# Windowed cross-attention block followed by a gated recurrent feed-forward over batches

A Trainium2 kernel in raw Bass, and a series of changes to it. Each change is traced through the code, then its result is given.

A Python scheduler builds one list, `steps`, slot by slot, and every engine's block walks that list in order and runs the bodies of the kinds it handles. One slot is one group of `HPG` = 4 heads of one 128-row tile; a 512-column PSUM tile holds a row of `D` and of `T`, so `G` and `TT` are 4, `SENT` is 9, `FIRST_CELL` 19, `OWN_BANKS` 20 and `FIRST_TWO` 36. Attention steps (`score`, `exp`, `recip`, `turn`, `value`, `proj`) are interleaved with the gate products that `cells` places from slot 19 on, and the products of one batch need the transposed, normalised rows of all its tiles. SP loads keys, values and rows by DMA, PE multiplies in split high and low parts, ACT evaluates `Tanh` and rounds, DVE and GPSIMD do the elementwise work. All order between engines comes from semaphores whose thresholds are mostly counted from the index of the step.

## The inputs

The reference program's inputs, by name, type and shape:

~~~text
x: float32 [8, 512, 512]
ctx_1024: float32 [8, 512, 512]
L0_xattn_W_proj: float32 [512, 512]
L0_xattn_b_proj: float32 [512]
L0_ffn_wf: float32 [512, 512]
L0_ffn_uf: float32 [512, 512]
L0_ffn_bf: float32 [512]
L0_ffn_wi: float32 [512, 512]
L0_ffn_ui: float32 [512, 512]
L0_ffn_bi: float32 [512]
L0_ffn_wc: float32 [512, 512]
L0_ffn_uc: float32 [512, 512]
L0_ffn_bc: float32 [512]
L0_ffn_wo: float32 [512, 512]
L0_ffn_uo: float32 [512, 512]
L0_ffn_bo: float32 [512]
L0_ffn_in_c: float32 [512]
~~~

## The kernel

This version passes the check below. Parts that the changes do not touch are left out, as marked.

~~~python
from contextlib import ExitStack
import concourse.bass as bass
from concourse import mybir
F32 = mybir.dt.float32
F32R = mybir.dt.float32r
ALU = mybir.AluOpType
ACT = mybir.ActivationFunctionType
P = 128
HEAD = 32
HPG = P // HEAD
WINDOW = 64
KEYS = P + 2 * WINDOW
EPS = 1e-5
NEG = -3.0e38
DMA = 16
def bass_xattn_ffn(nc, x, x_t, ctx_rows, ctx_t, w_proj, b_proj, w_gates, u_gates, biases, w_out, u_out, b_out, in_c,
                   out, x1_dram, x2_dram, x2t_dram, recip_dram):
    B, T, D = x.shape
    TT = T // P
    G = D // P
    SCALE = float(HEAD) ** -0.5
    NG = 3
    UNITS = NG * G
    TILES = B * TT
    SLOTS = TILES * G
    ALL_UNITS = B * UNITS
    KSTEPS = 2 * G
    KEY0 = [max(P * t - WINDOW, 0) for t in range(TT)]
    SEEN = [min(P * (t + 1) + WINDOW, T) - KEY0[t] for t in range(TT)]
    MASK0 = [WINDOW + KEY0[t] - (P * t - WINDOW) for t in range(TT)]
    MASKW = KEYS + 2 * WINDOW
    HALF_SEES = [[slice(max(P * t + WINDOW * (a - 1), 0) - KEY0[t], min(P * t + WINDOW * (a + 2), T) - KEY0[t])
                  for a in range(2)] for t in range(TT)]
    OWN0 = [P * t - KEY0[t] for t in range(TT)]
    BLK = 32
    SIDES = []
# ... lines 37 to 42 left out
    SIDE_Q = [slice(WINDOW if t == 0 else 0, WINDOW if t == TT - 1 else P) for t in range(TT)]
    FIRST_CELL = G * TT + 3
    OWN_BANKS = FIRST_CELL + 1
    WHOLE = OWN_BANKS // G
    SENT = 2 * TT + 1
    FIRST_TWO = G * SENT
    TURNED_X = SENT + 2
    XR = 4
    PAIR = 2
    MOVED = [j for j in range(SENT - 1, TILES) if j % TT < TT - 1]
    def moved(n):
        return sum(j < n for j in MOVED)
    def moves_landed(n):
        return DMA * (P // BLK) * moved(n)
    def by_tensor(n):
        return n - moved(n)
    def split_by(n):
        return max([j + 1 for j in range(n) if j not in MOVED], default=0)
    chunks = [(gt, u, k) for gt in range(NG) for u in (1, 0) for k in range(0, G, PAIR)]
    NCH = len(chunks)
    cell_order = [(u, k) for u in range(2) for k in range(G)]
    cell_order += [(u, G + k) for u in range(2) for k in range(G)]
    cell_order += [(u, k) for u in range(2, UNITS - 1) for k in range(KSTEPS)]
    cell_order += [(UNITS - 1, G + k) for k in range(G)] + [(UNITS - 1, k) for k in range(G)]
    state_read = max(j for j, (_, part) in enumerate(cell_order) if part >= G)
    orders = [[(u, k) for u in range(UNITS) for k in range(G)]] + [cell_order] * (B - 1)
    first_of = [{u: min(j for j, (v, _) in enumerate(o) if v == u) for u in range(UNITS)} for o in orders]
    last_of = [{u: max(j for j, (v, _) in enumerate(o) if v == u) for u in range(UNITS)} for o in orders]
    products = [(b, j) for b in range(B) for j in range(len(orders[b]))]
    PER_SLOT = [len(o) // (TT * G) for o in orders]
    def v_loads(i):
        if G * i >= OWN_BANKS:
            return 1 + (i % TT > 0) + (i % TT < TT - 1)
        return 2
    steps = []
    cells_done = 0
    gates_due = []
    renewals = []
    late = []
    def cells(n):
        nonlocal cells_done
        for b, j in products[cells_done:cells_done + n]:
            u, _ = orders[b][j]
            steps.append(("cell", (b, j)))
            if j == last_of[b][u]:
                steps.append(("gate", UNITS * b + u))
                gates_due.append((cells_done + products[cells_done:].index((b, j)), ("blend", UNITS * b + u)))
            if b > 0 and j == state_read:
                renewals.extend(("state", G * b + m) for m in range(G - 1))
        cells_done += min(n, len(products) - cells_done)
    def gates(ago=0):
        steps.extend(late)
        late.clear()
        while gates_due and cells_done - gates_due[0][0] > ago:
            _, (kind, unit) = gates_due.pop(0)
            steps.append((kind, unit))
            b, u = unit // UNITS, unit % UNITS
            if u == UNITS - 1 or (b == 0 and u % NG == NG - 1):
                late.append(("state", G * b + u // NG))
    def renew():
        steps.extend(renewals)
        renewals.clear()
    def tile_steps(kind, i):
        if 0 <= i < TILES:
            steps.append((kind, i))
# ... lines 108 to 111 left out
    SPLIT_AT = {1: [0], 2: [1], G: [2, 3], 2 * G: [4, 5, 6], 3 * G: [7, 8, 9], 4 * G: [10, 11]}
    LOAD_AT = {0: [0, 1, 2], 1: [3], G - 1: [4], G: [5], G + 2: [6], G + 3: [7], 2 * G + 2: [8], 2 * G + 3: [9],
               3 * G: [10], 3 * G + 1: [11]}
    STATE_CHUNKS = [max(c for c in range(NCH) if chunks[c][:2] == (gt, 1)) for gt in range(NG)]
    row_at = {G + 1: 0, 3 * G + 1: 1, 4 * G + 1: 2}
    n = 0
    while cells_done < len(products):
# ... lines 119 to 197 left out
        if s == 1 and early:
            tile_steps("resid", i - 1)
        if n - 1 in row_at:
            steps.append(("column", row_at[n - 1]))
        if n < SLOTS:
            steps.append(("turn", n))
        if s == 1 and early:
            tile_steps("stat2", i - 1)
            steps.extend(("rest", c) for c in SPLIT_AT.get(n - 1, [])[1:2])
        if s == 3 and early:
            tile_steps("ln1", i + 2)
        if early and n not in row_at:
            steps.append(("exp", n + 1))
        elif not early:
            cells(2)
            if s > 0:
                tile_steps((None, "query", "turn2", "spread")[s], (None, i + 1, i - 1, i)[s])
        if n + 2 < SLOTS:
            steps.append(("score", n + 2))
        if s == 1:
            tile_steps("ln2b", i - 1)
        if s == 3 and i >= WHOLE:
            tile_steps("mult", i)
        if early:
            tile_steps(("proj", "query", "turn2", "spread")[s], (i - 1, i + 1, i - 1, i)[s])
        elif n + 1 < SLOTS:
            steps.append(("exp", n + 1))
        if s == 1:
            tile_steps("query_out", i + 1)
        if n in row_at:
            steps.append(("exp", n + 1))
        if n < SLOTS:
            steps.append(("value", n))
        if n in row_at:
            steps.append(("row", row_at[n]))
        gates()
        if n - 1 in row_at:
            steps.append(("column_sum", row_at[n - 1]))
        if s == 2:
            steps.extend(("rest", c) for c in SPLIT_AT.get(n - 2, [])[2:3])
        if n + 1 < SLOTS:
            steps.append(("recip", n + 1))
            if n + 1 >= OWN_BANKS:
                steps.append(("sides", n + 1))
        if s == 0:
            tile_steps("ln1b", i + 1)
            steps.extend(("rest", c) for c in SPLIT_AT.get(n, [])[0:1])
            tile_steps("bias", i + 1)
            if not early:
                tile_steps("proj", i - 1)
                tile_steps("resid", i - 1)
                tile_steps("stat2", i - 1)
            if i + 2 <= SENT:
                tile_steps("load_k", i + 2)
            tile_steps("load_v", i + 1) if i > 0 else None
        if s == 2:
            tile_steps("load_x", i + 3)
            if not early:
                tile_steps("ln1", i + 2)
        if s == 3 and early:
            tile_steps("mult", i)
        if s == 3 and i >= WHOLE:
            tile_steps("halves", i)
        if n == FIRST_TWO - 1:
            steps += [("exp", n + 2), ("recip", n + 2), ("sides", n + 2)]
            tile_steps("ln1b", i + 2)
            tile_steps("bias", i + 2)
        if FIRST_CELL <= n < FIRST_CELL + 2:
            steps.append(("split_proj", PAIR * (n - FIRST_CELL)))
        steps.extend(("split", c) for c in SPLIT_AT.get(n, []))
        if 0 < n < G:
            steps.extend(("rest", c) for c in SPLIT_AT.get(n, []))
        if n == 0:
            steps.append(("half_bias", 0))
            steps.append(("halve_c0", 0))
        if n >= FIRST_CELL:
            cells(PER_SLOT[min((n - FIRST_CELL) // (TT * G), B - 1)] - 2)
        renew()
        n += 1
        if n == SLOTS + G:
            steps.append(("load_out", 0))
    gates()
    renew()
    gates()
    RING = 8
    items = [(B - 1, 0), (B - 2, 0), (B - 1, 1)] + [("base", t) for t in range(TT)]
    items += [(B - 1, t) for t in range(2, TT)] + [(B - 2, t) for t in range(1, TT)]
    FIRST_BASE = items.index(("base", 0))
    items += [(b, t) for b in range(B - 3, -1, -1) for t in range(TT)]
    emptied = [j for j, it in enumerate(items) if it[0] == "base"] + [j for j, it in enumerate(items) if it[0] != "base"]
    empty_at = {j: r for r, j in enumerate(emptied)}
    outs = [items[j] for j in emptied[TT:]]
    X1_RING = 4 + 2 * G
    HALF = D // 2
    H_RING = 6
    with ExitStack() as ctx:
        def sb(name, shape, dt):
            return ctx.enter_context(nc.sbuf_tensor(name, shape, dt))
        def pb(name):
            return ctx.enter_context(nc.psum_tensor(name, [P, 512], F32))
        def sem(name):
            return ctx.enter_context(nc.semaphore(name))
        gate_w = sb("gate_w", [P, NG, 2, 2, G, D], F32R)
        state = sb("state", [P, G, T], F32)
        with nc.sbuf_tensor("early_w", [P, 2 * G, D], F32) as early_w:
            raw_w = [early_w[:, k:k + PAIR, :] for k in range(0, 2 * G, PAIR)]
        RAW = len(raw_w)
# ... lines 305 to 334 left out
        MEAN, RSTD = HPG * G, HPG * G + 6
# ... lines 336 to 398 left out
            x2t_home[b] = gate_w[:, 1 + r // 2, r % 2]
        x2t_home[1] = x2t_home[B - 1]
        x2t_home[0] = x2t_home[B - 2]
        ps_turn = [ps_g[0] if n < OWN_BANKS else ps_a[n % 2 if n >= FIRST_TWO else 0] for n in range(SLOTS)]
        sides_t = keys[:, 1].rearrange("p g k -> p (g k)").rearrange("p (h q) -> p h q", q=P)
        own_home = [probs_t[:, 0:HPG] if n < FIRST_TWO or n % 2 == 0 else probs_t[:, HPG:2 * HPG] for n in range(SLOTS)]
        side_home = [sides_t[:, HPG * (n % 2):HPG * (n % 2) + HPG] if n >= FIRST_TWO else probs_t[:, HPG:2 * HPG]
                     for n in range(SLOTS)]
        score_at = [KEYS * (n % 2) if n >= FIRST_TWO + 2 else 0 for n in range(SLOTS)]
        key_home = [(i + 1) % 2 if i < SENT else 0 for i in range(TILES)]
        ps_ring = ps_a + [ps_v, ps_m] + ps_g
        block = ctx.enter_context(nc.Block())
        def need(eng, s, n):
            if n > 0:
                eng.wait_ge(s, n)
        @block.sync
        def _(sp):
            x_rows = x.rearrange("b (t p) n -> (b t) p n", p=P)
            x1_rows = x1_dram.rearrange("b (t p) n -> (b t) p n", p=P)
# ... lines 418 to 420 left out
            def load_x1(first, last):
                for o in range(first, last):
                    b, t = outs[o]
                    sp.dma_start(x1_ring[o % X1_RING], x1_rows[TT * b + t]).then_inc(x1_in[o % X1_RING], DMA)
            for kind, i in steps:
                b, t = (i // TT, i % TT) if isinstance(i, int) else (0, 0)
                if kind == "load_x":
                    need(sp, x1_out[i % XR], DMA * (i // XR))
                    need(sp, x2_done, i - XR + 1)
                    sp.dma_start(xr[:, i % XR, :], x_rows[i]).then_inc(x_in[i % XR], DMA)
                if kind == "load_k":
                    need(sp, scored, G * (i if i > SENT else i - 1))
                    sp.dma_start(keys[:, key_home[i], :, 0:SEEN[t]], k_cols[b, :, :, KEY0[t]:KEY0[t] + SEEN[t]])\
                      .then_inc(k_in[key_home[i]], DMA)
                if kind == "load_v":
                    need(sp, valued, G * (i - 1))
                    own = P * t if G * i >= OWN_BANKS else KEY0[t]
                    sp.dma_start(values[:, i % 2, 0], ctx_rows[b, own:own + P, :]).then_inc(v_in[i % 2], DMA)
                    if G * i < OWN_BANKS:
                        sp.dma_start(values[0:SEEN[t] - P, i % 2, 1], ctx_rows[b, own + P:own + SEEN[t], :])\
                          .then_inc(v_in[i % 2], DMA)
# ... lines 442 to 469 left out
                if kind == "send":
# ... lines 471 to 474 left out
                    sp.wait_ge(recip_sent, DMA * (sent + 1))
                    sp.wait_ge(spread, SENT)
                    sp.wait_ge(attn_split, i - WHOLE)
                    rows = recip_dram[i, 0:HPG * G, :].rearrange("(h g) q -> h (g q)", h=HPG)
                    sp.dma_start(recip_row, rows.unsqueeze(1).to_broadcast([HPG, HEAD, D])).then_inc(recip_in, DMA)
                if kind == "norm_rows":
                    sp.wait_ge(recip_sent, DMA * (i - SENT + 1))
                    sp.wait_ge(x2_turned, by_tensor(i))
                    need(sp, x2_sent, DMA * moved(i))
                    sp.wait_ge(q_ready, i + 2)
                    for a, row in enumerate((MEAN + 2 * (i % 2), RSTD + i % 2)):
                        sp.dma_start(norm_rows[:, a, :], recip_dram[i, row, :].partition_broadcast(P))                          .then_inc(norm_in, DMA)
                if kind == "load_q":
                    sp.wait_ge(scored, G * i)
                    sp.dma_start(queries[:, :, :], x_cols[b, :, :, t * P:(t + 1) * P]).then_inc(xt_in, DMA)
                if kind == ("keep_x2t" if i in MOVED else "turn2") and b < B - 2:
# ... lines 491 to 493 left out
                if kind == "load_out":
                    sp.wait_ge(scored, SLOTS)
                    sp.wait_ge(valued, SLOTS)
                    sp.dma_start(raw_wo, w_out.rearrange("(k p) n -> p k n", p=P)).then_inc(raw_in, DMA)
                    sp.dma_start(raw_uo, u_out.rearrange("(k p) n -> p k n", p=P)).then_inc(raw_in, DMA)
                    sp.wait_ge(xr_ready, TILES)
                    sp.dma_start(bp_row[:, :], b_out.partition_broadcast(P)).then_inc(bo_in, DMA)
                    sp.wait_ge(turned, SLOTS)
                    sp.wait_ge(turned_b, SLOTS)
                    for r in range(XR):
                        sp.wait_ge(x1_out[r], DMA * (TILES // XR))
                    load_x1(0, 4)
            def reload(b):
                for part in range(2):
                    sp.dma_start(x2t_home[b][:, part].bitcast(F32), x2t_dram[b, :, part]).then_inc(x2t_in[b], DMA)
# ... lines 509 to 536 left out
            for r in range(H_RING):
                sp.wait_ge(stored[r], DMA * (len(range(r, len(outs), H_RING)) + (r == last % H_RING)))
        @block.gpsimd
        def _(pool):
            pool.memset(ident[:, :], 0.0).then_inc(consts, 1)
            pool.memset(mask[:, :], 0.0).then_inc(consts, 1)
            pool.memset(half[:, :], -0.5).then_inc(consts, 1)
            pool.wait_ge(consts, 3)
            pool.affine_select(out=ident[:, :], in_=ident[:, :], compare_op=ALU.not_equal, fill=1.0,
                               base=0, pattern=[[-1, P]], channel_multiplier=1).then_inc(consts, 1)
            pool.affine_select(out=mask[:, :], in_=mask[:, :], compare_op=ALU.is_ge, fill=NEG,
                               base=-WINDOW, pattern=[[1, MASKW]], channel_multiplier=-1).then_inc(consts, 1)
            pool.wait_ge(consts, 5)
            pool.affine_select(out=mask[:, :], in_=mask[:, :], compare_op=ALU.is_ge, fill=NEG,
                               base=3 * WINDOW, pattern=[[-1, MASKW]], channel_multiplier=1).then_inc(consts, 1)
            for kind, i in steps:
                if kind == "ln1":
                    pool.wait_ge(var1, i + 1)
                    pool.tensor_tensor(rs1[:, i % 2:i % 2 + 1], ve1[:, i % 2:i % 2 + 1], half[:, :], ALU.pow)\
                        .then_inc(rstd1, 1)
                if kind == "bias":
                    if i < TURNED_X:
                        pool.wait_ge(ln1, i + 1)
                    else:
                        pool.wait_ge(stat1, i + 1)
                    if i == 0:
                        pool.wait_ge(bp_in, DMA)
                    pool.tensor_tensor(xr[:, i % XR, :], xr[:, i % XR, :], bp_row[:, :], ALU.add).then_inc(xr_ready, 1)
                if kind == "rest":
                    gt, u, k0 = chunks[i]
                    for k in range(k0, k0 + PAIR):
                        pool.wait_ge(w_hi, PAIR * i + k - k0 + 1)
                        pool.tensor_tensor(gate_w[:, gt, u, 1, k, :], raw_w[i % RAW][:, k - k0, :],
                                           gate_w[:, gt, u, 0, k, :].bitcast(F32), ALU.subtract).then_inc(w_lo, 1)
                if kind == "split_proj":
                    for k in range(i, i + PAIR):
                        pool.wait_ge(wp_hi, k + 1)
                        pool.tensor_tensor(proj_w[:, 1, k, :], wp[:, k, :], proj_w[:, 0, k, :].bitcast(F32),
                                           ALU.subtract).then_inc(wp_lo, 1)
                if kind == "halves":
                    pool.wait_ge(attn_round, i - WHOLE + 1)
                    need(pool, projected, i)
                    pool.tensor_tensor(attn_lo[:, :, :], attn if i < SENT else recip[:, :, :], attn_hi[:, :, :].bitcast(F32), ALU.subtract)\
                        .then_inc(attn_split, 1)
                if kind == "recip" and i < G * SENT:
                    pool.wait_ge(inverted, i + 1)
                    need(pool, spread, i // G)
                    pool.tensor_copy(recip[:, i % G, :].rearrange("p (h d) -> p h d", h=HPG),
                                     inv_rows[:, :, i % G].unsqueeze(2).to_broadcast([P, HPG, HEAD]))\
                        .then_inc(inv, 1)
                if kind == "stat2":
                    pool.wait_ge(var2, i + 1)
                    pool.tensor_tensor(rs2[:, i % 2:i % 2 + 1], ve2[:, i % 2:i % 2 + 1], half[:, :], ALU.pow)\
                        .then_inc(rstd2, 1)
            for o in range(len(outs) - 1):
                pool.wait_ge(tanhed, o + 1)
                pool.wait_ge(x1_in[o % X1_RING], DMA * (o // X1_RING + 1))
                row = h_ring[o % H_RING]
                pool.tensor_tensor(row, row, x1_ring[o % X1_RING], ALU.add).then_inc(summed, 1)
        @block.tensor
        def _(pe):
            def product(ps, lhs, rhs, start, stop):
                pe.matmul(ps, lhs[0], rhs[0], start=start, stop=False)
                pe.matmul(ps, lhs[0], rhs[1], start=False, stop=False)
                return pe.matmul(ps, lhs[1], rhs[0], start=False, stop=stop)
            def keep_busy(times):
                for _ in range(times):
                    pe.transpose(ps_v[:, 0:P], ident[:, :], ident[:, :])
            pe.wait_ge(consts, 4)
            keep_busy(16)
            for kind, i in steps:
# ... lines 608 to 707 left out
                if kind == "proj":
# ... lines 709 to 715 left out
                    else:
                        pe.wait_ge(wp_lo, G)
                        pe.wait_ge(attn_split, i - WHOLE + 1)
                        if i + 1 >= SENT:
                            pe.wait_ge(q_ready, min(i + 2, TURNED_X))
                        for k in range(G):
                            mm = product(ps_m[:, :], (attn_hi[:, k, :], attn_lo[:, k, :]),
# ... lines 723 to 731 left out
                if kind == "cell":
# ... lines 733 to 735 left out
                    if j == 0:
                        pe.wait_ge(w_lo, PAIR * NCH)
                        pe.wait_ge(turned_a, OWN_BANKS)
                        pe.wait_ge(turned_b, OWN_BANKS)
                        pe.wait_ge(x2_lo, TT * (b + 1))
                    if j == first_of[b][u]:
# ... lines 742 to 749 left out
                    mm = product(ps_g[u % 2][:, :], (w[:, 0, :], w[:, 1, :]), moving, j == first_of[b][u], j == last_of[b][u])
                    if j == last_of[b][u]:
                        mm.then_inc(gate_sum, 1)
                    if b > 0 and j == state_read:
                        mm.then_inc(state_used, 1)
            for j, (b, t) in enumerate(items):
                ps = ps_ring[j % RING]
                if j == 0:
                    pe.wait_ge(out_lo, G)
                if j == FIRST_BASE:
                    pe.wait_ge(out_lo, 2 * G)
                    pe.wait_ge(c_lo, G * B)
                if j == RING - 2:
                    pe.wait_ge(gated, ALL_UNITS)
                if j >= RING:
                    pe.wait_ge(emptied_ps, empty_at[j - RING] + 1)
                if b != "base" and b < B - 2:
                    pe.wait_ge(x2t_in[b], 2 * DMA)
                cols = slice(t * P, (t + 1) * P)
# ... lines 769 to 787 left out
        def _(act):
            act.dma_start(c0[:, :], in_c).then_inc(c_in, DMA)
            act.dma_start(bp_row[:, :], b_proj.partition_broadcast(P)).then_inc(bp_in, DMA)
            for gt in range(NG):
                act.dma_start(bias[:, gt, :], biases[gt]).then_inc(const_in, DMA)
            for kind, i in steps:
                if kind == "query_out":
# ... lines 795 to 817 left out
                if kind == "halves":
                    act.wait_ge(attn_t, i + 1)
                    need(act, projected, i)
                    act.activation(attn_hi[:, :, :], attn if i < SENT else recip[:, :, :], ACT.Copy).then_inc(attn_round, 1)
                if kind == "split_proj":
                    if i == 0:
# ... lines 824 to 840 left out
                    gt, u, k0 = chunks[i]
                    act.wait_ge(w_in[i], DMA)
                    for k in range(k0, k0 + PAIR):
                        act.activation(gate_w[:, gt, u, 0, k, :], raw_w[i % RAW][:, k - k0, :], ACT.Copy)\
                           .then_inc(w_hi, 1)
                if kind == "gate":
                    b, m, gt = i // UNITS, i % UNITS // NG, i % NG
                    act.wait_ge(gate_sum, i + 1)
                    if b == 0:
                        act.wait_ge(biased, gt + 1)
                    if gt == 2:
                        act.wait_ge(in_gate, G * b + m + 1)
                    else:
                        need(act, cell, G * b + m)
                    act.activation(gate[:, min(gt, 1), :], ps_g[i % 2][:, :], ACT.Tanh,
                                   bias=(first_bias if b == 0 else bias)[:, gt, m:m + 1],
                                   scale=1.0 if gt == 0 else 0.5).then_inc(gated, 1)
                    if i == ALL_UNITS - 3:
                        act.wait_ge(raw_in, 2 * DMA)
# ... lines 860 to 862 left out
                if kind == "state":
                    b, m = i // G, i % G
                    need(act, state_used, b)
                    act.wait_ge(cell, i + 1)
                    act.activation(state_hi[:, m, :], state[:, m, :], ACT.Copy, scale=0.5).then_inc(c_hi, 1)
            for o in range(len(outs) - 1):
                row = h_ring[o % H_RING]
                act.wait_ge(emptied_ps, TT + o + 1)
                act.activation(row, row, ACT.Tanh).then_inc(tanhed, 1)
            o = len(outs) - 1
            for c in range(2):
                row = h_ring[o % H_RING][:, HALF * c:HALF * (c + 1)]
                act.wait_ge(emptied_ps, TT + o + c + 1)
                act.activation(row, row, ACT.Tanh).then_inc(tanhed, 1)
        @block.vector
        def _(dve):
# ... lines 879 to 882 left out
            for kind, i in steps:
                if kind == "ln1":
# ... lines 885 to 890 left out
                    need(dve, rstd1, i - 1)
                    dve.tensor_scalar(ve1[:, r:r + 1], mv1[:, r, 1:2], EPS, None, ALU.add).then_inc(var1, 1)
                if kind == "ln1b":
                    r = i % 2
# ... lines 895 to 902 left out
                    dve.tensor_scalar(xn[:, :], xr[:, i % XR, :], mv1[:, r, 0:1], rs1[:, r:r + 1],
                                      ALU.subtract, ALU.mult).then_inc(ln1, 1)
                if kind == "query_norm":
                    mean, rstd = [norm_rows[:, a, :].unsqueeze(1).to_broadcast([P, G, P]) for a in range(2)]
                    dve.wait_ge(xt_in, DMA * (i - TURNED_X + 1))
                    dve.wait_ge(norm_in, 2 * DMA * (i - TURNED_X + 1))
                    dve.tensor_tensor(queries[:, :, :], queries[:, :, :], mean, ALU.subtract).then_inc(centred, 1)
                    dve.wait_ge(centred, i - TURNED_X + 1)
                    dve.tensor_tensor(queries[:, :, :], queries[:, :, :], rstd, ALU.mult).then_inc(q_ready, 1)
# ... lines 912 to 955 left out
                if kind == "mult":
                    dve.wait_ge(valued, G * (i + 1))
                    if i < SENT:
                        dve.wait_ge(recip_out, i + 1)
                        dve.tensor_tensor(tile_row[:, :], ps_v[:, :], tile_row[:, :], ALU.mult).then_inc(attn_t, 1)
                    else:
                        dve.wait_ge(recip_in, DMA * (i - SENT + 1))
                        dve.tensor_tensor(recip_row, ps_v[:, :], recip_row, ALU.mult).then_inc(attn_t, 1)
                if kind == "resid":
                    row = xr[:, i % XR, :]
                    dve.wait_ge(projected, i + 1)
                    dve.wait_ge(xr_ready, i + 1)
                    dve.tensor_tensor(row, ps_m[:, :], row, ALU.add).then_inc(x1_done, 1)
                if kind == "stat2":
                    r = i % 2
                    row = xr[:, i % XR, :]
                    dve.wait_ge(x1_done, i + 1)
                    dve.bn_stats(st2[:, r, :], row).then_inc(stat2, 1)
                    dve.wait_ge(stat2, i + 1)
                    dve.bn_aggr(mv2[:, r, :], st2[:, r, :]).then_inc(aggr2, 1)
                    dve.wait_ge(aggr2, i + 1)
                    need(dve, rstd2, i - 1)
                    dve.tensor_scalar(ve2[:, r:r + 1], mv2[:, r, 1:2], EPS, None, ALU.add).then_inc(var2, 1)
                if kind == "ln2b":
                    r = i % 2
                    dve.wait_ge(rstd2, i + 1)
                    dve.wait_ge(q_turned, min(i + 3, TURNED_X))
                    need(dve, x2_turned, by_tensor(i))
                    if i + 2 >= TURNED_X:
                        dve.wait_ge(q_ready, min(i + 3, TILES))
                    if i - 1 in MOVED:
                        dve.wait_ge(x2_lo, i)
                    dve.tensor_scalar(x2[:, :], xr[:, i % XR, :], mv2[:, r, 0:1], rs2[:, r:r + 1],
                                      ALU.subtract, ALU.mult).then_inc(x2_done, 1)
                if kind == "turn2" and i in MOVED:
                    b, t = i // TT, i % TT
                    dve.wait_ge(x2_moved, moves_landed(i + 1))
                    dve.wait_ge(q_ready, min(i + 4, TILES))
                    dve.transpose(x2[:, :].rearrange("p (k q) -> p k q", k=G),
                                  x2t[b % 2][:, 1, :, t * P:(t + 1) * P].bitcast(F32)).then_inc(x2_blocks, 1)
                if kind == ("turn2_lo" if isinstance(i, int) and i + 1 >= SENT else "turn2"):
# ... lines 997 to 999 left out
                    if i in MOVED:
                        dve.tensor_tensor(x2t[b % 2][:, 1, :, cols], x2[:, :].rearrange("p (k q) -> p k q", k=G),
                                          x2t[b % 2][:, 0, :, cols].bitcast(F32), ALU.subtract).then_inc(x2_lo, 1)
                        continue
                    dve.tensor_tensor(x2t[b % 2][:, 1, :, cols], ps_m[:, :].rearrange("p (k q) -> p k q", k=G),
                                      x2t[b % 2][:, 0, :, cols].bitcast(F32), ALU.subtract).then_inc(x2_lo, 1)
                if kind == "halve_c0":
                    dve.memset(c0_cols[:, :, :].bitcast(F32), 0.0).then_inc(c0_zero, 1)
                    dve.wait_ge(c0_hi, 1)
                    dve.tensor_tensor(c0_cols[:, :, 1], c0[:, :], c0_cols[:, :, 0].bitcast(F32), ALU.subtract)\
                       .then_inc(c0_lo, 1)
                if kind == "column":
                    dve.wait_ge(row_done, i + 1)
                    need(dve, biased, i)
                    for a in range(0, P, BLK):
                        row_part = ps_m[0:BLK, :].rearrange("p (m j) -> p m j", j=P)[:, :, a:a + BLK]
                        turn = dve.transpose(column_t[a:a + BLK, :, :], row_part)
                    turn.then_inc(column_turned, 1)
                if kind == "column_sum":
                    dve.wait_ge(column_turned, i + 1)
                    dve.wait_ge(bias_half, 1)
                    scale = 0.5 if i else 1.0
                    dve.scalar_tensor_tensor(out=first_bias[:, i, :], in0=column_t[:, :, 0], scalar=scale,
                                             in1=bias[:, i, :], op0=ALU.mult, op1=ALU.add).then_inc(column_sum, 1)
                    dve.wait_ge(column_sum, i + 1)
                    dve.scalar_tensor_tensor(out=first_bias[:, i, :], in0=column_t[:, :, 1], scalar=scale,
                                             in1=first_bias[:, i, :], op0=ALU.mult, op1=ALU.add).then_inc(biased, 1)
                if kind == "half_bias":
                    dve.wait_ge(const_in, DMA * NG)
                    dve.tensor_scalar(bias[:, 1:NG, :], bias[:, 1:NG, :], 0.5, None, ALU.mult).then_inc(bias_half, 1)
                if kind == "blend":
                    b, m, gt = i // UNITS, i % UNITS // NG, i % NG
                    if gt == 1:
                        dve.wait_ge(gated, i + 1)
                        dve.scalar_tensor_tensor(out=gate[:, 0, :], in0=gate[:, 1, :], scalar=1.0, in1=gate[:, 0, :],
                                                 op0=ALU.add, op1=ALU.mult).then_inc(in_gate, 1)
                    if gt == 2 and b == 0:
                        dve.wait_ge(c_in, DMA)
# ... lines 1038 to 1041 left out
                        if m == 0:
                            dve.wait_ge(wp_lo, G)
                            dve.wait_ge(projected, WHOLE)
                        dve.tensor_tensor(state[:, m, :], gate[:, 1, :], gate[:, 0, :], ALU.add).then_inc(cell, 1)
                    if gt == 2 and b > 0:
                        dve.wait_ge(gated, i + 1)
                        dve.scalar_tensor_tensor(out=gate[:, 1, :], in0=gate[:, 1, :], scalar=1.0, in1=state[:, m, :],
                                                 op0=ALU.add, op1=ALU.mult).then_inc(kept, 1)
                        dve.wait_ge(kept, G * b + m + 1)
                        dve.scalar_tensor_tensor(out=state[:, m, :], in0=gate[:, 1, :], scalar=0.5, in1=gate[:, 0, :],
                                                 op0=ALU.mult, op1=ALU.add).then_inc(cell, 1)
                    if i == ALL_UNITS - 2:
                        for k in range(2 * G):
                            lo, hi, raw = (wo_lo, wo_hi, raw_wo) if k < G else (uo_lo, uo_hi, raw_uo)
                            dve.wait_ge(out_hi, k + 1)
                            dve.tensor_tensor(lo[:, k % G, :], raw[:, k % G, :], hi[:, k % G, :].bitcast(F32),
                                              ALU.subtract).then_inc(out_lo, 1)
                if kind == "state":
                    m = i % G
# ... lines 1061 to 1066 left out
            for r, j in enumerate(emptied[:-1]):
# ... lines 1068 to 1070 left out
                if b == "base":
                    dve.tensor_tensor(base[:, t, :], ps[:, :], bp_row[:, :], ALU.add).then_inc(emptied_ps, 1)
                else:
                    o = r - TT
                    if o == 0:
                        dve.wait_ge(emptied_ps, TT)
                    need(dve, stored[o % H_RING], DMA * (o // H_RING))
                    dve.tensor_tensor(h_ring[o % H_RING], ps[:, :], base[:, t, :], ALU.add).then_inc(emptied_ps, 1)
            o = len(outs) - 1
            b, t = outs[o]
# ... lines 1081 to 1092 left out
def kernel(x, ctx_1024, L0_xattn_W_proj, L0_xattn_b_proj, L0_ffn_wf, L0_ffn_uf, L0_ffn_bf, L0_ffn_wi,
# ... lines 1094 to 1097 left out
    def transposed(a):
        return np.ascontiguousarray(np.swapaxes(np.asarray(a), -1, -2))
    def columns(a):
        return np.ascontiguousarray(np.asarray(a).reshape(-1, P).T)
# ... lines 1102 to 1112 left out
    d = {n: nc.dram_tensor(n, a.shape, mybir.dt.from_np(a.dtype), kind="ExternalInput").ap()
         for n, a in arrays.items()}
    out = nc.dram_tensor("out", arrays["x"].shape, F32, kind="ExternalOutput").ap()
    x1_dram = nc.dram_tensor("x1_dram", arrays["x"].shape, F32, kind="Internal").ap()
    B, T, D = arrays["x"].shape
    x2_dram = nc.dram_tensor("x2_dram", (B * T // P, P, D), F32, kind="Internal").ap()
    recip_dram = nc.dram_tensor("recip_dram", (B * T // P, HEAD, P), F32, kind="Internal").ap()
    x2t_dram = nc.dram_tensor("x2t_dram", (B, P, 2, D // P, T), F32, kind="Internal").ap()
# ... lines 1121 to 1127 left out
~~~

## The check

Each version is built for the chip and then run in the instruction-level simulator with its race detector on. The run must end, and the outputs must be finite and agree with the reference within bounds. A version can fail by a data race (a PSUM bank conflict among them), a semaphore race, a deadlock, NaN or inf, wrong values, a read of memory that it has not written, or a refusal by the build. The simulator fills memory that was never written with NaN and refuses most reads of bytes that still belong to an earlier tile.

## Change 1, to the kernel above

~~~diff
--- before.py
+++ after.py
@@ -847,7 +847,7 @@
                     b, m, gt = i // UNITS, i % UNITS // NG, i % NG
                     act.wait_ge(gate_sum, i + 1)
                     if b == 0:
-                        act.wait_ge(biased, gt + 1)
+                        act.wait_ge(biased, NG)
                     if gt == 2:
                         act.wait_ge(in_gate, G * b + m + 1)
                     else:
~~~

For batch 0, the ACT gate step now waits for `biased` to reach `NG` instead of `gt + 1` before it reads `first_bias`. Two things are to be checked: whether all `NG` increments of `biased` come from steps that need no batch-0 gate to finish first, and whether `biased` reaches exactly `NG` through the `column_sum` steps that `row_at` places.

In the printed code `biased` is raised only in DVE's `column_sum` body, which waits for `column_turned`, `bias_half` and its own `column_sum`. `column_turned` comes from the `column` body, which waits for `row_done` and earlier values of `biased`; `bias_half` comes from `half_bias` in slot 0 after the bias DMAs. A `gate` entry is appended only by `cells`, and the printed `cells` calls begin in slot `FIRST_CELL` = 19. Slot 19 places one product and slot 20 three, so unit 0 of batch 0 is complete, and the first `gate` appended, in slot 20. None of those printed waits names `gated`, `gate_sum` or `cell`.

`row_at` is `{5: 0, 13: 1, 17: 2}`. The test `n - 1 in row_at` appends `column_sum` 0, 1 and 2 in slots 6, 14 and 18, and each ends in one `.then_inc(biased, 1)`. The count is therefore 3 = `NG` after slot 18, two slots ahead of the first `gate`, so the longer wait on ACT closes no circle, and a wait for 3 covers every `gt + 1`.

Verdict: it passes the check.

Result: the version passed the check.

## Change 2, on top of change 1

This one passes the check and is taken as given; some later changes start from it.

~~~diff
--- before.py
+++ after.py
@@ -210,18 +210,21 @@
             steps.append(("exp", n + 1))
         elif not early:
             cells(2)
+            if n + 1 < SLOTS:
+                steps.append(("exp", n + 1))
             if s > 0:
                 tile_steps((None, "query", "turn2", "spread")[s], (None, i + 1, i - 1, i)[s])
         if n + 2 < SLOTS:
             steps.append(("score", n + 2))
         if s == 1:
             tile_steps("ln2b", i - 1)
+        recip_first = early and s == 2
+        if recip_first:
+            steps.append(("recip", n + 1))
         if s == 3 and i >= WHOLE:
             tile_steps("mult", i)
         if early:
             tile_steps(("proj", "query", "turn2", "spread")[s], (i - 1, i + 1, i - 1, i)[s])
-        elif n + 1 < SLOTS:
-            steps.append(("exp", n + 1))
         if s == 1:
             tile_steps("query_out", i + 1)
         if n in row_at:
@@ -236,7 +239,8 @@
         if s == 2:
             steps.extend(("rest", c) for c in SPLIT_AT.get(n - 2, [])[2:3])
         if n + 1 < SLOTS:
-            steps.append(("recip", n + 1))
+            if not recip_first:
+                steps.append(("recip", n + 1))
             if n + 1 >= OWN_BANKS:
                 steps.append(("sides", n + 1))
         if s == 0:
@@ -271,7 +275,7 @@
             steps.append(("half_bias", 0))
             steps.append(("halve_c0", 0))
         if n >= FIRST_CELL:
-            cells(PER_SLOT[min((n - FIRST_CELL) // (TT * G), B - 1)] - 2)
+            cells(PER_SLOT[min((n - FIRST_CELL) // (TT * G), B - 1)] - (2 if s > 0 else 3))
         renew()
         n += 1
         if n == SLOTS + G:
@@ -550,6 +554,18 @@
             pool.affine_select(out=mask[:, :], in_=mask[:, :], compare_op=ALU.is_ge, fill=NEG,
                                base=3 * WINDOW, pattern=[[-1, MASKW]], channel_multiplier=1).then_inc(consts, 1)
             for kind, i in steps:
+                if kind == "column_sum":
+                    pool.wait_ge(column_turned, i + 1)
+                    pool.wait_ge(bias_half, 1)
+                    row = first_bias[:, i, :]
+                    pool.tensor_tensor(row, column_t[:, :, 0], column_t[:, :, 1], ALU.add).then_inc(column_sum, 1)
+                    pool.wait_ge(column_sum, (1, 2, 4)[i])
+                    if i > 0:
+                        pool.tensor_tensor(row, row, half[:, :].to_broadcast([P, G]), ALU.mult).then_inc(column_sum, 1)
+                        pool.wait_ge(column_sum, (1, 3, 5)[i])
+                        pool.tensor_tensor(row, bias[:, i, :], row, ALU.subtract).then_inc(biased, 1)
+                    else:
+                        pool.tensor_tensor(row, row, bias[:, i, :], ALU.add).then_inc(biased, 1)
                 if kind == "ln1":
                     pool.wait_ge(var1, i + 1)
                     pool.tensor_tensor(rs1[:, i % 2:i % 2 + 1], ve1[:, i % 2:i % 2 + 1], half[:, :], ALU.pow)\
@@ -1015,15 +1031,6 @@
                         row_part = ps_m[0:BLK, :].rearrange("p (m j) -> p m j", j=P)[:, :, a:a + BLK]
                         turn = dve.transpose(column_t[a:a + BLK, :, :], row_part)
                     turn.then_inc(column_turned, 1)
-                if kind == "column_sum":
-                    dve.wait_ge(column_turned, i + 1)
-                    dve.wait_ge(bias_half, 1)
-                    scale = 0.5 if i else 1.0
-                    dve.scalar_tensor_tensor(out=first_bias[:, i, :], in0=column_t[:, :, 0], scalar=scale,
-                                             in1=bias[:, i, :], op0=ALU.mult, op1=ALU.add).then_inc(column_sum, 1)
-                    dve.wait_ge(column_sum, i + 1)
-                    dve.scalar_tensor_tensor(out=first_bias[:, i, :], in0=column_t[:, :, 1], scalar=scale,
-                                             in1=first_bias[:, i, :], op0=ALU.mult, op1=ALU.add).then_inc(biased, 1)
                 if kind == "half_bias":
                     dve.wait_ge(const_in, DMA * NG)
                     dve.tensor_scalar(bias[:, 1:NG, :], bias[:, 1:NG, :], 0.5, None, ALU.mult).then_inc(bias_half, 1)
~~~

## Change 3, on top of change 2

~~~diff
--- before.py
+++ after.py
@@ -210,8 +210,6 @@
             steps.append(("exp", n + 1))
         elif not early:
             cells(2)
-            if n + 1 < SLOTS:
-                steps.append(("exp", n + 1))
             if s > 0:
                 tile_steps((None, "query", "turn2", "spread")[s], (None, i + 1, i - 1, i)[s])
         if n + 2 < SLOTS:
@@ -225,6 +223,8 @@
             tile_steps("mult", i)
         if early:
             tile_steps(("proj", "query", "turn2", "spread")[s], (i - 1, i + 1, i - 1, i)[s])
+        elif n + 1 < SLOTS:
+            steps.append(("exp", n + 1))
         if s == 1:
             tile_steps("query_out", i + 1)
         if n in row_at:
@@ -275,7 +275,7 @@
             steps.append(("half_bias", 0))
             steps.append(("halve_c0", 0))
         if n >= FIRST_CELL:
-            cells(PER_SLOT[min((n - FIRST_CELL) // (TT * G), B - 1)] - (2 if s > 0 else 3))
+            cells(PER_SLOT[min((n - FIRST_CELL) // (TT * G), B - 1)] - 2)
         renew()
         n += 1
         if n == SLOTS + G:
~~~

In non-early slots `exp` returns to its place after `score` and `mult`, and the `cells` call at the slot's end again subtracts 2 for every `s`. Two things are to be checked: whether each slot has exactly one `exp`, ahead of its `recip`, and whether each batch's first cell follows the steps that bring `x2_lo` to `TT * (b + 1)`.

The `exp` append moves from behind `cells(2)` to the `elif n + 1 < SLOTS` of the `if early:` line. Both places run under `not early` and `n + 1 < SLOTS`, so an iteration still appends one `("exp", n + 1)`; the extra entries for slot 37 that slot 35 appends are untouched. In early slots it comes from `if early and n not in row_at`, or in slots 5, 13 and 17 from `if n in row_at`. The early `recip` of `recip_first` stands in slots 2, 6, 10, 14 and 18, none of them in `row_at`, so `exp` is already ahead of `("score", n + 2)` there. In the other slots that the printed lines build, `recip` is appended after `gates()`, behind `exp`.

Batch 0 needs `x2_lo` at 4: `("turn2", 3)` stands in slot 18, and the first cell in slot 19. Slot 19 places one cell and slots 20 to 34 three each, 46 in all. `cells(2)` of slot 35 places indices 46 and 47, and its end call, `PER_SLOT[1] - 2` = 4, begins with index 48. `("turn2", 7)`, the eighth `x2_lo`, stands in slot 34. For the later batches the `cells` calls are again those of the kernel at the top, so their products stand where they stand in that kernel, which passes.

Verdict: it passes the check.

Result: the version passed the check.

## Change 4, on top of change 1

~~~diff
--- before.py
+++ after.py
@@ -216,6 +216,9 @@
             steps.append(("score", n + 2))
         if s == 1:
             tile_steps("ln2b", i - 1)
+        recip_first = early and s == 2
+        if recip_first:
+            steps.append(("recip", n + 1))
         if s == 3 and i >= WHOLE:
             tile_steps("mult", i)
         if early:
~~~

In early slots with `s == 2`, a `recip` step for slot `n + 1` is appended after `score`, and the existing `recip` append remains. Two things are to be checked: whether the number of `recip` steps per slot agrees with the counts awaited on `inverted` and `inv`, and whether the `exp` of slot `n + 1` precedes every `recip` that uses its result.

The new lines append `("recip", n + 1)` when `early and s == 2`, and the later `if n + 1 < SLOTS:` appends it again in the same slot. That doubles `recip` 3, 7, 11, 15 and 19, first in slot 2. GPSIMD's body shows the counting: `pool.wait_ge(inverted, i + 1)`, then a copy of `inv_rows[:, :, i % G]`, then one increment of `inv`. `inverted` must thus rise once per slot.

In slot 2 the reciprocals of slot 3 are written into `inv_rows[:, :, 3]` twice. The second write carries the same index and thresholds, all met by then, so no wait sets it behind the first write. Nor does a threshold that depends only on `i` = 3 hold it back for GPSIMD's copy, which the first increment has released. The unordered second write is the race, in the first doubled slot. A second fault follows: `inverted` stands at 5 after the two entries for slot 3, so GPSIMD's wait for slot 4 can pass while `inv_rows[:, :, 0]` still holds slot 0.

The `exp` place holds. Slot 2 is not in `row_at`, so `("exp", 3)` is appended ahead of `("score", 4)` and of both `recip` entries.

Verdict: it fails with a data race.

Result: the version failed with a data race.

~~~text
RaceCondition: Single-core race (core 0)
WRITE(invsum) without proper synchronization with prior op WRITE(invsum) which is DVE instruction #63, but this WRITE is only synchronized with DVE instructions through #52.
Prior Instruction I-11455 : DVE Reciprocal wait:S[expd]>=16 out=[dt.float32@invsum_set+3:[[32, 128], [4, 4]]] in=[dt.float32@rowsum_set+12:[[32, 128], [1, 4]]]  update:S[inverted]++1
Current Instruction I-11457 : DVE Reciprocal wait:S[expd]>=16 out=[dt.float32@invsum_set+3:[[32, 128], [4, 4]]] in=[dt.float32@rowsum_set+12:[[32, 128], [1, 4]]]  update:S[inverted]++1
~~~

## Change 5, on top of change 2

~~~diff
--- before.py
+++ after.py
@@ -248,6 +248,7 @@
             steps.extend(("rest", c) for c in SPLIT_AT.get(n, [])[0:1])
             tile_steps("bias", i + 1)
             if not early:
+                cells(1)
                 tile_steps("proj", i - 1)
                 tile_steps("resid", i - 1)
                 tile_steps("stat2", i - 1)
@@ -275,7 +276,7 @@
             steps.append(("half_bias", 0))
             steps.append(("halve_c0", 0))
         if n >= FIRST_CELL:
-            cells(PER_SLOT[min((n - FIRST_CELL) // (TT * G), B - 1)] - (2 if s > 0 else 3))
+            cells(PER_SLOT[min((n - FIRST_CELL) // (TT * G), B - 1)] - 2)
         renew()
         n += 1
         if n == SLOTS + G:
~~~

A `cells(1)` call is added before `proj` in non-early `s == 0` slots, and the `cells` call at the slot's end subtracts 2 for every `s`. Two things are to be checked: whether the loop still reaches `n == SLOTS + G`, where `load_out` is appended, and whether each batch's first cell still follows the steps that bring `x2_lo` to `TT * (b + 1)`.

`cells` changes `cells_done` and the list, not `n`; `load_out` is due at `n == SLOTS + G`, far behind the slots in which batch 1 begins. That place does not decide.

The first cell of batch 1 is product 48, where PE waits for `x2_lo` at `TT * (b + 1)` = 8. The eighth increment belongs to `("turn2", 7)`, appended in slot 34 behind `cells(2)` and the `exp` entry. Slot 19 places one cell. From slot 20 to 34, slots with `s == 0` now place 2 + 1 + 1 = 4 and the others 2 + 1 = 3. Slots 20 to 33 hold four of the former (20, 24, 28, 32) and ten of the latter, so 1 + 16 + 30 = 47 are placed. `cells(2)` of slot 34 places 47 and 48.

PE meets product 48 with `x2_lo` at 7. DVE raises it to 8 only by subtracting tile 7's rounded half from the transpose in `ps_m`. Tile 7 is below `SENT - 1`, the start of `MOVED`, so PE makes that transpose itself, in the entry behind product 48. PE and DVE wait for each other for good.

Verdict: it deadlocks.

Result: the version deadlocked.

~~~text
DeadlockException: Deadlock detected!
simulate(): machine quiescent with 7 timeline(s) still parked — deadlock:
  Core 0: DVE waits for ACT, ACT waits for PE, PE waits for DVE.
  Core 0: DVE is stuck at I-12190 (TensorTensor, kernel.py:1021): x2_hi (Sem210) is 7 and must be >= 8. ACT I-9740 (Activation, kernel.py:855) would add 1, but ACT is stuck at it; 24 more instructions would add to it.
  Core 0: ACT is stuck at I-9740 (Activation, kernel.py:855): x2_turned (Sem226) is 7 and must be >= 8. PE I-3269 (Matmult, kernel.py:747) would add 1, but comes 8 instructions after I-3259, where PE is stuck; 6 more instructions would add to it.
[cut]
~~~

## Change 6, on top of change 2

~~~diff
--- before.py
+++ after.py
@@ -225,6 +225,8 @@
             tile_steps("mult", i)
         if early:
             tile_steps(("proj", "query", "turn2", "spread")[s], (i - 1, i + 1, i - 1, i)[s])
+        elif n + 1 < SLOTS:
+            steps.append(("exp", n + 1))
         if s == 1:
             tile_steps("query_out", i + 1)
         if n in row_at:
@@ -248,6 +250,7 @@
             steps.extend(("rest", c) for c in SPLIT_AT.get(n, [])[0:1])
             tile_steps("bias", i + 1)
             if not early:
+                cells(1)
                 tile_steps("proj", i - 1)
                 tile_steps("resid", i - 1)
                 tile_steps("stat2", i - 1)
~~~

The change adds an `elif` that appends `exp` for slot `n + 1` after `mult` in non-early slots, and a `cells(1)` call before `proj` at `s == 0`. Two things are to be checked: whether each slot's `exp` appears as often as its consumers' semaphore counts assume, and whether the cell placed before `proj` waits only on steps that can already have completed.

The version it starts from already appends `("exp", n + 1)` behind `cells(2)` in non-early slots with `n + 1 < SLOTS`. The new `elif n + 1 < SLOTS` hangs on the `if early:` line and runs in the same slots. From slot 20 on the entry is doubled: `("exp", 21)` stands both ahead of and behind `("score", 22)`. A body sees only `i`, so ACT, where exponentials run, issues slot 21's work twice with equal destinations and thresholds. The first entry has met those thresholds, so nothing holds the second until the first write of slot 21's probabilities has finished. The Trainium skill's VectorE page says that program order alone does not make a read after a write safe on the same engine, ScalarE included. This is a race, and the surplus increments also release counting consumers a slot early.

The cell ahead of `proj` is harmless. At `s == 0` the end call is `PER_SLOT[0] - 3` = 0, so such a slot places three. The added cells of batch 0 are products 3, 15, 27 and 39, the last of their units; none has `j == 0`, so none waits for `x2_lo`. The doubled `exp` decides.

Verdict: it fails with a data race.

Result: the version failed with a data race.

~~~text
RaceCondition: Single-core race (core 0)
READ(probs) without proper synchronization with prior op WRITE(probs) which is Activation instruction #153, but this READ is only synchronized with Activation instructions through #148.
Prior Instruction I-9477 : ACT Activation wait:S[masked]>=85 out=[dt.float32@probs_set+1024:[[2048, 128], [1, 256]], dt.float32@rowsum_set+20:[[32, 128], [1, 1]]] in=[dt.float32@probs_set+1024:[[2048, 128], [1, 256]], dt.float32@rowmin_set+4:[[8, 128], [1, 1]], -1, 0] func=ActivationFunctionType.Exp  update:S[expd]++1
[cut]
~~~

## Change 7, on top of change 2

~~~diff
--- before.py
+++ after.py
@@ -204,14 +204,12 @@
         if s == 1 and early:
             tile_steps("stat2", i - 1)
             steps.extend(("rest", c) for c in SPLIT_AT.get(n - 1, [])[1:2])
-        if s == 3 and early:
+        if s == 3 and early and n < FIRST_CELL:
             tile_steps("ln1", i + 2)
         if early and n not in row_at:
             steps.append(("exp", n + 1))
         elif not early:
             cells(2)
-            if n + 1 < SLOTS:
-                steps.append(("exp", n + 1))
             if s > 0:
                 tile_steps((None, "query", "turn2", "spread")[s], (None, i + 1, i - 1, i)[s])
         if n + 2 < SLOTS:
@@ -225,6 +223,8 @@
             tile_steps("mult", i)
         if early:
             tile_steps(("proj", "query", "turn2", "spread")[s], (i - 1, i + 1, i - 1, i)[s])
+        elif n + 1 < SLOTS:
+            steps.append(("exp", n + 1))
         if s == 1:
             tile_steps("query_out", i + 1)
         if n in row_at:
@@ -233,14 +233,17 @@
             steps.append(("value", n))
         if n in row_at:
             steps.append(("row", row_at[n]))
+        sides_first = n in (FIRST_CELL + 3, FIRST_CELL + 4)
+        if sides_first:
+            steps.append(("recip", n + 1))
+            steps.append(("sides", n + 1))
         gates()
         if n - 1 in row_at:
             steps.append(("column_sum", row_at[n - 1]))
         if s == 2:
             steps.extend(("rest", c) for c in SPLIT_AT.get(n - 2, [])[2:3])
         if n + 1 < SLOTS:
-            if not recip_first:
-                steps.append(("recip", n + 1))
+            steps.append(("recip", n + 1))
             if n + 1 >= OWN_BANKS:
                 steps.append(("sides", n + 1))
         if s == 0:
@@ -248,6 +251,7 @@
             steps.extend(("rest", c) for c in SPLIT_AT.get(n, [])[0:1])
             tile_steps("bias", i + 1)
             if not early:
+                cells(1)
                 tile_steps("proj", i - 1)
                 tile_steps("resid", i - 1)
                 tile_steps("stat2", i - 1)
@@ -268,6 +272,8 @@
             tile_steps("bias", i + 2)
         if FIRST_CELL <= n < FIRST_CELL + 2:
             steps.append(("split_proj", PAIR * (n - FIRST_CELL)))
+        if n == FIRST_CELL:
+            tile_steps("ln1", i + 2)
         steps.extend(("split", c) for c in SPLIT_AT.get(n, []))
         if 0 < n < G:
             steps.extend(("rest", c) for c in SPLIT_AT.get(n, []))
~~~

The change restores the later `exp`, adds `cells(1)`, moves one `ln1`, appends `recip` and `sides` before `gates()` in two slots, and makes the later `recip` append unconditional. Two things are to be checked: whether each slot has as many `recip` and `sides` steps as the semaphore counts assume, and whether each tile's `ln1` appears once, before its `ln1b`.

The version it starts from appends `("recip", n + 1)` after `score` when `recip_first` holds, in slots 2, 6, 10, 14 and 18, and skips the later append there. The diff keeps the first append and drops the guard `if not recip_first:`. Slot 2 therefore lists `("recip", 3)` twice. GPSIMD reads `inv_rows[:, :, i % G]` after `pool.wait_ge(inverted, i + 1)`, so one increment per slot is assumed. The second entry rewrites `inv_rows[:, :, 3]` with thresholds that the first has already met, so no wait orders it behind the first write: a race.

The surplus does further harm: `inverted` reaches 5 after the two entries for slot 3, and GPSIMD's copy for slot 4 may read `inv_rows[:, :, 0]` while it still holds slot 0. `sides_first` doubles `recip` and `sides` in slots 22 and 23 as well, a second fault that comes twenty slots later.

The `ln1` place holds. Early slots 3, 7, 11 and 15 give tiles 2 to 5, slot 19 now appends tile 6 near its end, and `("ln1b", 6)` stands in slot 20.

Verdict: it fails with a data race.

Result: the version failed with a data race.

~~~text
RaceCondition: Single-core race (core 0)
WRITE(invsum) without proper synchronization with prior op WRITE(invsum) which is DVE instruction #63, but this WRITE is only synchronized with DVE instructions through #52.
Prior Instruction I-11480 : DVE Reciprocal wait:S[expd]>=16 out=[dt.float32@invsum_set+3:[[32, 128], [4, 4]]] in=[dt.float32@rowsum_set+12:[[32, 128], [1, 4]]]  update:S[inverted]++1
Current Instruction I-11482 : DVE Reciprocal wait:S[expd]>=16 out=[dt.float32@invsum_set+3:[[32, 128], [4, 4]]] in=[dt.float32@rowsum_set+12:[[32, 128], [1, 4]]]  update:S[inverted]++1
~~~

## Change 8, to the kernel above

~~~diff
--- before.py
+++ after.py
@@ -70,10 +70,10 @@
     last_of = [{u: max(j for j, (v, _) in enumerate(o) if v == u) for u in range(UNITS)} for o in orders]
     products = [(b, j) for b in range(B) for j in range(len(orders[b]))]
     PER_SLOT = [len(o) // (TT * G) for o in orders]
+    SIDE_HALVES = [[a for a in range(2) if (t > 0, t < TT - 1)[a]] for t in range(TT)]
+    SIDE_COL = [[0, OWN0[t] + P] for t in range(TT)]
     def v_loads(i):
-        if G * i >= OWN_BANKS:
-            return 1 + (i % TT > 0) + (i % TT < TT - 1)
-        return 2
+        return 1 + len(SIDE_HALVES[i % TT])
     steps = []
     cells_done = 0
     gates_due = []
@@ -237,7 +237,7 @@
             steps.extend(("rest", c) for c in SPLIT_AT.get(n - 2, [])[2:3])
         if n + 1 < SLOTS:
             steps.append(("recip", n + 1))
-            if n + 1 >= OWN_BANKS:
+            if n + 1 >= FIRST_TWO:
                 steps.append(("sides", n + 1))
         if s == 0:
             tile_steps("ln1b", i + 1)
@@ -247,9 +247,11 @@
                 tile_steps("proj", i - 1)
                 tile_steps("resid", i - 1)
                 tile_steps("stat2", i - 1)
-            if i + 2 <= SENT:
+            if i + 2 < SENT:
                 tile_steps("load_k", i + 2)
             tile_steps("load_v", i + 1) if i > 0 else None
+        if n == FIRST_TWO - 3:
+            tile_steps("load_k", SENT)
         if s == 2:
             tile_steps("load_x", i + 3)
             if not early:
~~~

The change makes `v_loads` count one load plus `SIDE_HALVES` for every tile, starts `sides` at `FIRST_TWO`, and appends tile `SENT`'s `load_k` at slot `FIRST_TWO - 3`. Two things are to be checked: whether `v_loads(i)` equals the DMAs that `load_v` issues on `v_in` for each tile, and whether slots from `OWN_BANKS` to `FIRST_TWO - 1` need no `sides` step.

SP's `load_v` body issues one DMA and, under `if G * i < OWN_BANKS:`, a second one, so tiles 0 to 4 put two DMAs on `v_in[i % 2]`. `SIDE_HALVES` is `[[1], [0, 1], [0, 1], [0]]`. The new `v_loads` gives 2 for tile 0 but 3 for tile 1. Tile 1's two DMAs bring `v_in[1]` to 32, while three loads mean 48, and PE needs tile 1's values at `("value", 4)` in slot 4.

The next increment of `v_in[1]` belongs to tile 3, whose `load_v` is appended in slot 8. SP must first pass `("load_k", 3)` of slot 4, which needs `scored` at `G * (i - 1)` = 8. PE has scored slots 0 to 6, since `("score", 6)` precedes `("value", 4)`; `("score", 7)` stands in slot 5, behind it. PE waits for SP and SP for PE.

The other place is a second fault. From tile 5 on `own` is `P * t`, yet slots 20 to 35 get no `sides`. PE stops at slot 4 before that matters.

Verdict: it deadlocks.

Result: the version deadlocked.

~~~text
DeadlockException: Deadlock detected!
simulate(): machine quiescent with 8 timeline(s) still parked — deadlock:
  Core 0: PE waits for SP, SP waits for PE.
  Core 0: PE is stuck at I-1815 (EventSemaphore, just before kernel.py:678): v_in1 (Sem107) is 32 and must be >= 48. SP I-92 (DMACopy, kernel.py:440) would add 16, but comes 10 instructions after I-74, where SP is stuck; 36 more instructions would add to it.
  Core 0: SP is stuck at I-74 (DMACopy, kernel.py:435): scored (Sem218) is 7 and must be >= 8. PE I-1850 (Matmult, kernel.py:642) would add 1, but comes 25 instructions after I-1815, where PE is stuck; 120 more instructions would add to it.
[cut]
~~~
